# A change to a kernel

A Trainium2 kernel in raw Bass. Each change is traced through the code before it is run; then its result is given, and at the end why.

## The inputs

The reference program's inputs, by name, type and shape:

~~~text
x: float32 [2, 1024, 256]
ctx_1024: float32 [2, 64, 256]
mask_Bx1x1xS2_ff0: float32 [2, 1, 1, 64]
L0_attn_fwd_norm: float32 [256]
L0_attn_fwd_inproj: float32 [1024, 256]
L0_attn_fwd_convw: float32 [512, 4]
L0_attn_fwd_convb: float32 [512]
L0_attn_fwd_xproj: float32 [96, 512]
L0_attn_fwd_dtw: float32 [512, 64]
L0_attn_fwd_dtb: float32 [512]
L0_attn_fwd_Alog: float32 [512, 16]
L0_attn_fwd_Dp: float32 [512]
L0_attn_fwd_outproj: float32 [256, 512]
L0_attn_bwd_norm: float32 [256]
L0_attn_bwd_inproj: float32 [1024, 256]
L0_attn_bwd_convw: float32 [512, 4]
L0_attn_bwd_convb: float32 [512]
L0_attn_bwd_xproj: float32 [96, 512]
L0_attn_bwd_dtw: float32 [512, 64]
L0_attn_bwd_dtb: float32 [512]
L0_attn_bwd_Alog: float32 [512, 16]
L0_attn_bwd_Dp: float32 [512]
L0_attn_bwd_outproj: float32 [256, 512]
L0_attn_normf: float32 [256]
L0_xattn_Wq: float32 [256, 256]
L0_xattn_Wk: float32 [256, 256]
L0_xattn_Wv: float32 [256, 256]
L0_xattn_Wo: float32 [256, 256]
L0_ffn_ln1_g: float32 [256]
L0_ffn_ln1_b: float32 [256]
L0_ffn_ln2_g: float32 [256]
L0_ffn_ln2_b: float32 [256]
L0_ffn_w_qkv: float32 [256, 768]
L0_ffn_w_o: float32 [256, 256]
L0_ffn_w_gate: float32 [256, 8]
L0_ffn_w1: float32 [8, 256, 1024]
L0_ffn_b1: float32 [8, 1024]
L0_ffn_w2: float32 [8, 1024, 256]
L0_ffn_b2: float32 [8, 256]
L1_attn_norm_w: float32 [256]
L1_attn_in_proj_w: float32 [1024, 256]
L1_attn_conv_w: float32 [512, 1, 4]
L1_attn_conv_b: float32 [512]
L1_attn_x_proj_w: float32 [48, 512]
L1_attn_dt_proj_w: float32 [512, 16]
L1_attn_dt_proj_b: float32 [512]
L1_attn_A_log: float32 [512, 16]
L1_attn_D: float32 [512]
L1_attn_out_proj_w: float32 [256, 512]
L1_xattn_Wq: float32 [256, 256]
L1_xattn_bq: float32 [256]
L1_xattn_Wk: float32 [256, 256]
L1_xattn_bk: float32 [256]
L1_xattn_Wv: float32 [256, 256]
L1_xattn_bv: float32 [256]
L1_xattn_Wo: float32 [256, 256]
L1_xattn_bo: float32 [256]
L1_ffn_cn_w1: float32 [256, 256]
L1_ffn_cn_b1: float32 [256]
L1_ffn_cn_w2: float32 [256, 128]
L1_ffn_cn_b2: float32 [128]
L1_ffn_cn_w3: float32 [128, 64]
L1_ffn_cn_b3: float32 [64]
L1_ffn_cn_w4: float32 [64, 1]
L1_ffn_cn_b4: float32 [1]
L1_ffn_gc_w1: float32 [256, 128]
L1_ffn_gc_b1: float32 [128]
L1_ffn_gc_w2: float32 [128, 64]
L1_ffn_gc_b2: float32 [64]
L1_ffn_gc_w3: float32 [64, 1]
L1_ffn_gc_b3: float32 [1]
L1_ffn_adaptive_range: float32 [1]
~~~

## The kernel

This version passes the check below. Parts that the changes do not touch are left out, as marked.

~~~python
from contextlib import ExitStack
import concourse.bass as bass
from concourse import mybir
F32 = mybir.dt.float32
BF16 = mybir.dt.bfloat16
ACT = mybir.ActivationFunctionType
ALU = mybir.AluOpType
AX = mybir.AxisListType
P = 128
B, S, D = 2, 1024, 256
T = B * S
KD = D // P
CH = 512
NCH = T // CH
BCH = S // CH
EI = 512
EB = EI // P
NS = 16
# ... lines 19 to 21 left out
EPS = 1e-5
class Core:
    def __init__(self, nc, ctx, dram):
        self.nc, self.ctx, self.dram = nc, ctx, dram
# ... lines 26 to 29 left out
class Scope:
    def __init__(self, core):
        self.core, self.stack = core, ExitStack()
# ... lines 33 to 40 left out
        core = self.core
# ... lines 42 to 45 left out
        for sem in self.sems:
            core.nc.gpsimd.sem_clear(sem)
        core.cleared += self.sems
    def sb(self, name, shape, dt=F32):
        return self.stack.enter_context(self.core.nc.sbuf_tensor(self.tag + name, shape, dt))
    def psum(self, name, shape, dt=F32):
        return self.stack.enter_context(self.core.nc.psum_tensor(self.tag + name, shape, dt))
    def sem(self, name):
        self.sems.append(self.core.nc.alloc_semaphore(self.tag + name))
        return self.sems[-1]
# ... lines 56 to 62 left out
def start(core, consts):
    nc = core.nc
    with core.scope() as s:
        ident, ones = consts["ident"], consts["ones"]
# ... lines 67 to 87 left out
def norm(core, consts, src, dst, center, weight=None, bias=None, add_to=None, prefetch=()):
    with core.scope() as s:
        psum = s.psum("stat", [P, 2 * NCH, CH])
# ... lines 91 to 160 left out
        def _(act):
# ... lines 162 to 166 left out
            for c in range(NCH):
                act.wait_ge(var_ready, c + 1)
                act.activation(rstd[:, c, :], psum[:, c + NCH, :], ACT.Ln, bias=consts["eps"][:, 0:1])\
                   .then_inc(log_ready, 1)
            for c in range(NCH):
                act.wait_ge(log_ready, c + 1)
# ... lines 173 to 179 stand in the diff
    return units - lent(units)
def mixers(core, consts, xn, res, x, runs, post, source=None):
    dram = core.dram
    CHUNKS = [(r, b, c) for r in range(len(runs)) for b in range(B) for c in range(BCH)]
    NC = len(CHUNKS)
    PER_RUN = B * BCH
    steps = runs[0][2]
    with core.scope() as s:
        w_in = s.sb("w_in", [P, KD, 2 * EI])
        w_x = s.sb("w_x", [P, EB, XD])
        w_dt = s.sb("w_dt", [steps, EI])
        w_out = s.sb("w_out", [P, EB, D])
        taps = s.sb("taps", [P, EB * TAPS, P])
        cols = [s.sb(f"cols{r}", [P, 3, EB]) for r in range(len(runs))]
        a_neg = [s.sb(f"a_neg{r}", [P, EB * NS]) for r in range(len(runs))]
        in_x_loaded, in_z_loaded, x_loaded, dt_loaded, out_loaded, taps_loaded, small_loaded = (
            s.sem("in_x_loaded"), s.sem("in_z_loaded"), s.sem("x_loaded"), s.sem("dt_loaded"), s.sem("out_loaded"),
# ... lines 197 to 203 stand in the diff
        relu = pad[:, :, 0:CH]
        bc = s.sb("bc", [P, 2 * NS, CH])
        dbu = s.sb("dbu", [P, TERMS, CH])
        hc = s.sb("hc", [P, PRODUCTS, CH])
        y = [dx[:, p, 0:KD, :] for p in range(2)]
# ... lines 209 to 221 stand in the diff
        ln_log, rms_log, ln_rstd_ready, rms_rstd_ready = (s.sem("ln_log"), s.sem("rms_log"), s.sem("ln_rstd_ready"),
                                                          s.sem("rms_rstd_ready"))
        xn_ready, res_ready = s.sem("xn_ready"), s.sem("res_ready")
        work_ready = [s.sem("work_ready0"), s.sem("work_ready1")]
        work_free = [s.sem("work_free0"), s.sem("work_free1")]
        a_ready, x_scaled, z_scaled, front = s.sem("a_ready"), s.sem("x_scaled"), s.sem("z_scaled"), s.sem("front")
        u_ready, gate_ready, soft_step, soft_ready = (s.sem("u_ready"), s.sem("gate_ready"), s.sem("soft_step"),
                                                      s.sem("soft_ready"))
        dt_ready, dx_ready, stored = s.sem("dt_ready"), s.sem("dx_ready"), s.sem("stored")
# ... lines 231 to 267 stand in the diff
            r, b, c = CHUNKS[g]
            if not runs[r][3]:
                return t[:, k, (b * BCH + c) * CH:(b * BCH + c + 1) * CH]
# ... lines 271 to 273 left out
        def _(sp):
            def reload(w, tile_part, key, loaded):
                sp.wait_ge(work_ready[w % 2], w // 2 + 1)
                sp.dma_start(tile_part, key).then_inc(loaded, 16)
            def store_rows(g):
                w = tile["rows", g, 0]
                sp.wait_ge(work_free[w % 2], w // 2 + 1)
# ... lines 281 to 288 left out
            sp.dma_start(w_in[:, :, 0:EI], dram[f"{first}_in"][:, :, 0:EI]).then_inc(in_x_loaded, 16)
            sp.dma_start(taps[:], dram[f"{first}_taps"]).then_inc(taps_loaded, 16)
            for r, run in enumerate(runs):
                sp.dma_start(cols[r][:], dram[f"{run[0]}_cols"]).then_inc(small_loaded, 16)
                sp.dma_start(a_neg[r][:], dram[f"{run[0]}_alog"]).then_inc(small_loaded, 16)
            sp.dma_start(w_x[:], dram[f"{first}_x"]).then_inc(x_loaded, 16)
            sp.dma_start(w_dt[:], dram[f"{first}_dt"]).then_inc(dt_loaded, 16)
            sp.dma_start(w_in[:, :, EI:2 * EI], dram[f"{first}_in"][:, :, EI:2 * EI]).then_inc(in_z_loaded, 16)
            sp.dma_start(w_out[:], dram[f"{first}_out"]).then_inc(out_loaded, 16)
            store_rows(0)
            for n in range(0, NS, 2):
                spread(0, n)
            for g in range(NC):
                if g + 2 < NC and (g + 2) % PER_RUN == 0:
                    name = runs[CHUNKS[g + 2][0]][0]
# ... lines 304 to 316 stand in the diff
                if g + 1 < NC:
                    for n in range(0, NS, 2):
                        sp.wait_ge(product_ready, own((g + 1) * UNITS - NS + n + 2))
                        spread(g + 1, n)
        @block.tensor
        def _(pe):
            def mean(c):
                if source is not None:
# ... lines 325 to 347 left out
            def conv(g, m, j):
                w, source = tile["conv", g, m], tile["x", g, m]
# ... lines 350 to 356 left out
            def in_z(g, m, k):
                w = tile["gate", g, m]
                if k == 0:
                    pe.wait_ge(z_scaled, KD * (CHUNKS[g][0] + 1))
                    pe.wait_ge(work_free[w % 2], w // 2)
                mm = pe.matmul(bank(w), w_in[:, k, EI + m * P:EI + (m + 1) * P], tokens(xn, k, g),
                               start=(k == 0), stop=(k == KD - 1))
                if k == KD - 1:
                    mm.then_inc(work_ready[w % 2], 1)
            def rows(g, k):
                w = tile["rows", g, 0]
                if k == 0:
                    pe.wait_ge(x_loaded, 16 * (CHUNKS[g][0] + 1))
                    if g:
                        pe.wait_ge(u_ready, g)
                    else:
                        for source in (tile["conv", 0, EB - 2], tile["conv", 0, EB - 1]):
                            pe.wait_ge(work_free[source % 2], source // 2 + 1)
                    pe.wait_ge(work_free[w % 2], w // 2)
                mm = pe.matmul(bank(w)[0:XD], w_x[:, k, :], u[:, g % 2, k, :], start=(k == 0), stop=(k == EB - 1))
                if k == EB - 1:
                    mm.then_inc(work_ready[w % 2], 1)
            def steps_of(g, m):
                w, source = tile["dt", g, m], tile["rows", g, 0]
                if m == 0:
                    pe.wait_ge(dt_loaded, 16 * (CHUNKS[g][0] + 1))
                    pe.wait_ge(work_free[source % 2], source // 2 + 1)
                pe.wait_ge(work_free[w % 2], w // 2)
                pe.matmul(bank(w), w_dt[:, m * P:(m + 1) * P], xd[0:steps, :], start=True, stop=True)\
                  .then_inc(work_ready[w % 2], 1)
            def total(g, i):
# ... lines 388 to 402 stand in the diff
                    pe.wait_ge(out_loaded, 16 * (CHUNKS[g][0] + 1))
                    pe.wait_ge(y_ready, EB * (g + 1))
                    pe.wait_ge(work_free[w % 2], w // 2)
                mm = pe.matmul(bank(w), w_out[:, k, m * P:(m + 1) * P], dx[:, g % 2, k, :], start=(k == 0), stop=(k == EB - 1))
                if k == EB - 1:
                    mm.then_inc(work_ready[w % 2], 1)
            def var(g, k):
                w = tile["var", g, 0]
                if k == 0:
                    pe.wait_ge(squared, g + 1)
                    pe.wait_ge(work_free[w % 2], w // 2)
                mm = pe.matmul(bank(w), consts["ones"][:], square[g % 2][:, k, :], start=(k == 0), stop=(k == KD - 1))
                if k == KD - 1:
                    mm.then_inc(work_ready[w % 2], 1)
# ... lines 417 to 423 left out
            for m in range(EB):
                for j in range(TAPS):
                    conv(0, m, j)
            variance(1)
            mean(3)
            for k in range(EB):
                rows(0, k)
            for m in range(EB):
                steps_of(0, m)
# ... lines 433 to 438 stand in the diff
                for i in range(UNITS):
# ... lines 440 to 457 stand in the diff
            if post is not None:
                for k in range(KD):
                    var(NC - 1, k)
        @block.vector
        def _(dve):
            def scan(g, i):
                unit = g * UNITS + i
                begin = 0.0 if CHUNKS[g][2] == 0 else state[:, i:i + 1]
                if CHUNKS[g][2] and i == 0:
                    dve.wait_ge(kept, (g + 1) // 2 * (UNITS // 2))
                    dve.wait_ge(kept_lent, (g + 1) // 2 * sum(LENT))
# ... lines 469 to 477 stand in the diff
                dve.wait_ge(scanned, unit + 1)
                at = unit % SCANS
                if LENT[i - 1]:
                    dve.tensor_copy(state[:, i:i + 1], psum[:, at, CH - 1:CH]).then_inc(kept, 1)
                else:
                    dve.tensor_copy(state[:, i - 1:i + 1].unsqueeze(2), psum[:, at - 1:at + 1, CH - 1:CH]).then_inc(kept, 1)
            def weigh(unit):
                n = unit % NS
                dve.wait_ge(scanned, unit + 1)
                if unit % UNITS < NS:
                    dve.wait_ge(row_loaded[n // 2], 16 * (unit // UNITS + 1))
                if unit >= PRODUCTS:
# ... lines 490 to 501 stand in the diff
                                  ALU.subtract).then_inc(ln_centered, 1)
            def scale_xn(c):
                dve.wait_ge(rms_rstd_ready, c + 1)
                dve.tensor_tensor(xn[:, :, at(c)], res[:, :, at(c)],
                                  rms_rstd[c % 2].unsqueeze(1).to_broadcast([P, KD, CH]), ALU.mult).then_inc(xn_ready, 1)
            def add_res(g, m):
                if m == 0 and g < NCH:
                    dve.wait_ge(res_ready, KD * (g + 1))
                for other in (tile["out", g, 0], tile["out", g, 1]):
                    dve.wait_ge(work_ready[other % 2], other // 2 + 1)
                w = tile["out", g, m]
                dve.tensor_tensor(y[g % 2][:, m, :], bank(w), tokens(res, m, g), ALU.add).then_inc(work_free[w % 2], 1)
            def scale_y(g, m):
                dve.wait_ge(rstd_ready, g + 1)
                dve.scalar_tensor_tensor(out=y[g % 2][:, m, :], in0=y[g % 2][:, m, :], scalar=post[:, m:m + 1], in1=rstd[g % 2],
                                         op0=ALU.mult, op1=ALU.mult).then_inc(normed, 1)
            center(0)
            center(1)
            scale_xn(0)
# ... lines 521 to 531 stand in the diff
                    unit = g * UNITS + i
                    if g == 0 and i in (4, 8):
                        scale_xn(KD + i // 4 - 1)
                    scan(g, i)
                    if CHUNKS[g][2] + 1 < BCH and i % 2:
# ... lines 537 to 554 stand in the diff
                for m in range(KD):
                    scale_y(NC - 1, m)
        @block.scalar
        def _(act):
# ... lines 559 to 563 left out
            def rms_of(c):
# ... lines 565 to 567 left out
                act.activation(rms_rstd[c % 2], stat(c, 1), ACT.Ln, bias=consts["eps"][:, 1:2], scale=1.0 + EPS)\
# ... lines 569 to 571 left out
            def ln_of(c):
                if c >= 2:
                    act.wait_ge(res_ready, KD * (c - 1))
                act.activation(ln_rstd[c % 2], stat(c, 1), ACT.Ln, bias=consts["eps"][:, 0:1]).then_inc(ln_log, 1)
                act.wait_ge(ln_log, c + 1)
                act.activation(ln_rstd[c % 2], ln_rstd[c % 2], ACT.Exp, scale=-0.5).then_inc(ln_rstd_ready, 1)
            def silu_conv(m):
                w = tile["conv", 0, m]
                act.wait_ge(work_ready[w % 2], w // 2 + 1)
                act.activation(u[:, 0, m, :], bank(w), ACT.Silu, bias=cols[0][:, 0, m:m + 1])\
                   .then_inc(work_free[w % 2], 1)
            def store_x(g, m):
                w = tile["x", g, m]
                if m == 0:
                    act.wait_ge(front, g + 1)
                act.wait_ge(work_ready[w % 2], w // 2 + 1)
# ... lines 588 to 595 stand in the diff
            def silu_u(g):
                for w in (tile["conv", g, EB - 2], tile["conv", g, EB - 1]):
                    act.wait_ge(work_free[w % 2], w // 2 + 1)
# ... lines 599 to 610 stand in the diff
                w = tile["rows", g, 0]
                if g:
                    act.wait_ge(stored, 16 * g)
                act.wait_ge(work_ready[w % 2], w // 2 + 1)
                act.activation(xd[:], bank(w)[0:XD], ACT.Copy).then_inc(work_free[w % 2], 1)
# ... lines 616 to 631 stand in the diff
                act.activation(square[g % 2], y[g % 2], ACT.Square).then_inc(squared, 1)
            def log_var(g):
                w = tile["var", g, 0]
                act.wait_ge(work_ready[w % 2], w // 2 + 1)
                act.activation(rstd[g % 2], bank(w), ACT.Ln, bias=consts["eps"][:, 0:1]).then_inc(work_free[w % 2], 1)
            def exp_var(g):
                w = tile["var", g, 0]
                act.wait_ge(work_free[w % 2], w // 2 + 1)
                act.activation(rstd[g % 2], rstd[g % 2], ACT.Exp, scale=-0.5).then_inc(rstd_ready, 1)
            def decay(g, i):
                unit = g * UNITS + i
                if i % NS == 0:
                    act.wait_ge(dt_ready, unit // NS + 1)
                if unit >= SCANS and LENT[(unit - SCANS) % UNITS]:
# ... lines 646 to 652 stand in the diff
            square_x(1)
            rms_of(0)
            ln_of(0)
            square_x(2)
            act.wait_ge(small_loaded, 32 * len(runs))
            for r in range(len(runs)):
                act.activation(a_neg[r][:], a_neg[r][:], ACT.Exp).then_inc(a_ready, 1)
            for r in range(len(runs)):
                act.wait_ge(a_ready, len(runs) + r)
                act.activation(a_neg[r][:], a_neg[r][:], ACT.Copy, scale=-1.0).then_inc(a_ready, 1)
# ... lines 663 to 671 left out
            for m in range(EB):
                store_steps(0, m)
# ... lines 674 to 677 left out
            act.wait_ge(a_ready, 2 * len(runs))
            for g in range(NC):
                for i in range(UNITS):
                    decay(g, i)
                    if g == 0 and i == 5:
                        rms_of(3)
# ... lines 684 to 711 stand in the diff
                square_y(NC - 1)
                log_var(NC - 1)
                exp_var(NC - 1)
        @block.gpsimd
        def _(pool):
            def scale_in(r, z, k):
                half = w_in[:, k, z * EI:(z + 1) * EI]
                pool.wait_ge((in_x_loaded, in_z_loaded)[z], 16 * (r + 1))
                pool.tensor_scalar(half, half, runs[r][1][:, k:k + 1], None, ALU.mult)\
                    .then_inc((x_scaled, z_scaled)[z], 1)
            def scale_res(c):
                pool.wait_ge(xn_ready, c + 1)
                pool.wait_ge(ln_rstd_ready, c + 1)
                for k in range(KD):
                    pool.tensor_tensor(res[:, k, at(c)], res[:, k, at(c)], ln_rstd[c % 2], ALU.mult).then_inc(res_ready, 1)
            def begin_pad(g):
                if g:
                    pool.wait_ge(dt_ready, EB * g)
                if CHUNKS[g][2] == 0:
                    pool.memset(pad[:, :, 0:TAPS - 1], 0.0).then_inc(front, 1)
# ... lines 732 to 739 stand in the diff
                elif g >= 2 and post is not None:
                    pool.wait_ge(normed, KD * (g - 1))
                elif g >= 2:
# ... lines 743 to 753 stand in the diff
                else:
                    w = tile["out", g, m]
                    pool.wait_ge(work_free[w % 2], w // 2 + 1)
                pool.tensor_tensor(tokens(x, m, g), tokens(x, m, g), y[g % 2][:, m, :], ALU.add).then_inc(x_added, 1)
            def term(g, i):
                unit = g * UNITS + i
                n = i % NS
                if n == 0:
                    pool.wait_ge(dx_ready, unit // NS + 1)
                if i < NS:
                    pool.wait_ge(row_loaded[n // 2], 16 * (g + 1))
                if unit >= TERMS:
                    pool.wait_ge(scanned, unit - TERMS + 1)
                pool.tensor_tensor(dbu[:, unit % TERMS, :], dx[:, g % 2, i // NS, :], bc[:, 2 * n, :], ALU.mult)\
                    .then_inc(dbu_ready, 1)
            def weigh_lent(unit):
                i = unit % UNITS
                pool.wait_ge(scanned, unit + 1)
# ... lines 772 to 784 stand in the diff
            for g in range(NC):
                for i in range(UNITS):
                    if g == 0 and i in (12, 18):
                        scale_res(KD + (i - 12) // 6)
# ... lines 789 to 812 stand in the diff
HD = D // H
SK = 64
QT = S // P
HB = P // HD
PAIRS = H // 2
def cross_attention(core, consts, name, x, causal):
    dram = core.dram
    with core.scope() as s:
        w = s.sb("w", [P, 4, KD, D])
        bias = s.sb("bias", [P, 3, KD])
# ... lines 823 to 842 left out
        SC, GB = 0, 4
# ... lines 844 to 896 left out
        def _(pe):
# ... lines 898 to 926 left out
            def var(c):
                if c < 2:
                    pe.wait_ge(squared, c + 1)
                    for k in range(KD):
                        mm = pe.matmul(stat_bank(c, 1), consts["ones"][:], square[:, c % 2, k, :],
                                       start=(k == 0), stop=(k == KD - 1))
                else:
                    pe.wait_ge(centered, c + 1)
                    pe.wait_ge(square_paired, c - 1)
                    mm = pe.matmul(stat_bank(c, 1), consts["ones"][:], pair[:, 1, :], start=True, stop=True)
                mm.then_inc(var_ready, 1)
# ... lines 938 to 950 left out
            def rows(c, i):
                b, n = c // BCH, c * TILES + i
                if i == 0:
                    pe.wait_ge(q_stored, KD * (c + 1))
                if n == 0:
                    pe.wait_ge(kd_ready, B * KD)
                    pe.wait_ge(k_stored, KD)
                    pe.wait_ge(vd_ready, B)
                if i < 2 and c:
                    pe.wait_ge(probs_ready, 4 * (c - 1) + 3 + i)
                if i >= 2:
                    pe.wait_ge(maxed, n - 1)
                late_here = causal and c % BCH == 0 and i == 0
                for hb in range(KD):
                    bank = banks[:, SC + 2 * (i % 2) + hb, :]
                    mm = pe.matmul(bank, q[:, hb, n * P:(n + 1) * P], kd[:, b, hb, :, :],
                                   start=True, stop=causal and not late_here)
                    if late_here:
                        pe.wait_ge(mask_ready, 1)
                        mm = pe.matmul(bank, consts["identb"][:], late[:, 0:SK].unsqueeze(1).to_broadcast([P, HB, SK]),
                                       start=False, stop=True)
                    if not causal:
                        if n == 0:
                            pe.wait_ge(mask_stored, 3 * 16)
                            pe.wait_ge(made, 3)
                        mm = pe.matmul(bank, ones3[:], maskb[:, b, :].unsqueeze(1).to_broadcast([3, HB, SK]),
                                       start=False, stop=True)
                mm.then_inc(scored, 1)
# ... lines 979 to 1034 left out
            def out(c):
                if c == 0:
                    pe.wait_ge(o_loaded, 16)
                pe.wait_ge(o_ready, KD * (c + 1))
                if c + 2 < NCH:
                    pe.wait_ge(q_stored, KD * (c + 3))
                for m in range(KD):
                    for k in range(KD):
                        mm = pe.matmul(banks[:, GB + m, :], w[:, 3, k, m * P:(m + 1) * P], o[:, c % 2, k, :],
                                       start=(k == 0), stop=(k == KD - 1))
                    mm.then_inc(out_ready, 1)
# ... lines 1046 to 1072 left out
        def _(dve):
# ... lines 1074 to 1078 left out
            def scale(c):
# ... lines 1080 to 1238 left out
        def _(pool):
# ... lines 1240 to 1256 left out
            def scale(c):
# ... lines 1258 to 1279 left out
WEIGHT_BANKS = (2, 3, 7)
E = 8
F = 1024
FB = F // P
def self_attention(core, consts, x, h, res, lns, zero):
    dram = core.dram
    with core.scope() as s:
# ... lines 1287 to 1331 left out
        UNITS = [(t, 0) for t in range(4)] + [(t, 1) for t in range(QT)]
# ... lines 1333 to 1395 left out
        def _(pe):
# ... lines 1397 to 1439 left out
            def max_tile(q, k):
# ... lines 1441 to 1451 left out
                bank = banks[:, i % 2, :]
# ... lines 1453 to 1466 left out
            def weight_tile(q, u, j):
# ... lines 1468 to 1480 left out
                bank = banks[:, WEIGHT_BANKS[i % len(WEIGHT_BANKS)], :]
# ... lines 1482 to 1543 left out
            for t in range(B * QT):
                bank = banks[:, t // 2 % 4, :]
# ... lines 1546 to 1670 left out
        def _(act):
# ... lines 1672 to 1676 left out
            def rstd_of(c):
# ... lines 1678 to 1680 left out
                act.activation(rstd[:, c % 2, 0, :], banks[:, VARS[c], :], ACT.Ln, bias=consts["eps"][:, 1:2],
                               scale=1.0 + EPS).then_inc(h_log, 1)
# ... lines 1683 to 1690 left out
            def split_qk(c, m):
# ... lines 1692 to 1695 left out
                act.activation(parts[:, c % 2, 0, m, :], banks[:, QK_BANKS[c][m], :], ACT.Copy,
                               scale=HD ** -0.5 if m < KD else 1.0).then_inc(split, 1)
# ... lines 1698 to 1788 left out
def experts(core, consts, h, res, x, xs_d, blank):
    dram = core.dram
    with core.scope() as s:
        NT = B * QT
        w_gate = s.sb("w_gate", [P, KD, E])
        b2 = s.sb("b2", [E, D])
        before = s.sb("before", [P, E, E])
# ... lines 1796 to 1802 left out
        shifted, prob, rank, kept, gate, picked, mask, count = (small[:, n] for n in range(8))
# ... lines 1804 to 1813 left out
        place = s.sb("place", [P, 2, NT], mybir.dt.int32)
# ... lines 1815 to 1834 left out
        loaded, step, exp_done, logits_ready = s.sem("loaded"), s.sem("step"), s.sem("exp_done"), s.sem("logits_ready")
        turned_ready, ht_ready = s.sem("turned_ready"), s.sem("ht_ready")
        mask_ready, counted, gate_ready, flat_ready, gate_stored = (
# ... lines 1838 to 1847 left out
        bias_ready, half_ready, y_ready, y_turned, added = (s.sem("bias_ready"), s.sem("half_ready"), s.sem("y_ready"),
# ... lines 1849 to 1883 left out
        def _(pe):
# ... lines 1885 to 1950 left out
            def bias(t2):
# ... lines 1952 to 2068 left out
        def _(act):
# ... lines 2070 to 2082 left out
            for b in range(NB):
                for f in range(FB):
# ... lines 2085 to 2088 left out
                    act.activation(hidden[:, b % 2, f, :], up[:, f, :], ACT.Gelu_apprx_tanh,
                                   bias=w1[:, b % 2, KD * F + f:KD * F + f + 1]).then_inc(hidden_ready, 1)
# ... lines 2091 to 2111 left out
def coupling(core, consts, r, x, out):
    dram = core.dram
    CYCLES = 3
    with core.scope() as s:
# ... lines 2116 to 2136 left out
        psum = s.psum("psum", [P, 8, CH])
        loaded, made, step = s.sem("loaded"), s.sem("made"), s.sem("step")
# ... lines 2139 to 2255 left out
        def _(dve):
            count = [1]
# ... lines 2258 to 2289 left out
def cols(a, n):
    return a.reshape(n, P).T
def rows(a):
    return a.reshape(-1, P, a.shape[-1]).transpose(1, 0, 2)
# ... lines 2294 to 2373 left out
def program(nc, dram, out, stages=range(6)):
    with ExitStack() as ctx:
        core = Core(nc, ctx, dram)
        def sb(name, shape, dt=F32):
            return ctx.enter_context(nc.sbuf_tensor(name, shape, dt))
        x = sb("x", [P, KD, T])
        consts = {"ident": sb("ident", [P, P]), "ones": sb("ones", [P, P]),
                  "eps": sb("eps", [P, 2]), "one": sb("one", [P, 1]), "norms": sb("norms", [P, 4, KD]), "identb": sb("identb", [P, P], BF16),
                  "head_mask": sb("head_mask", [P, HB]),
                  "pair_mask": sb("pair_mask", [P, 2])}
# ... lines 2384 to 2424 left out
    dram = {k: nc.dram_tensor(f"in_{k}", v.shape, mybir.dt.from_np(v.dtype), kind="ExternalInput").ap()
            for k, v in arrays.items()}
# ... lines 2427 to 2431 left out
~~~

## The check

Each version is built for the chip and then run in the instruction-level simulator with its race detector on. The run must end, and the outputs must be finite and agree with the reference within bounds. A version can fail by a data race, a semaphore race, a deadlock, NaN or inf, wrong values, a read of memory that it has not written, or a refusal by the build. The simulator fills memory that was never written with NaN and refuses most reads of bytes that still belong to an earlier tile.

## Change 1, to the kernel above

~~~diff
--- before.py
+++ after.py
@@ -173,7 +173,8 @@
                 act.activation(rstd[:, c, :], rstd[:, c, :], ACT.Exp, scale=-0.5).then_inc(rstd_ready, 1)
 UNITS = EB * NS
 SCANS, TERMS, PRODUCTS = 4, 3, 4
-LENT = [i < 3 * NS and i % 4 == 2 for i in range(UNITS)]
+LENT = [i < 3 * NS and i % NS in (2, 6, 8, 12, 14) for i in range(UNITS)]
+GATED, STEPS = 12, 6
 def lent(units):
     return units // UNITS * sum(LENT) + sum(LENT[:units % UNITS])
 def own(units):
@@ -197,7 +198,7 @@
             s.sem("taps_loaded"), s.sem("small_loaded"))
         first = runs[0][0]
         u = s.sb("u", [P, 2, EB, CH])
-        dt = s.sb("dt", [P, 2, EB, CH])
+        dt = s.sb("dt", [P, STEPS, CH])
         dx = s.sb("dx", [P, 2, EB, CH])
         gate = s.sb("gate", [P, EB, CH])
         pad = s.sb("pad", [P, EB, CH + TAPS - 1])
@@ -209,13 +210,14 @@
         square = [dx[:, p, KD:2 * KD, :] for p in range(2)]
         rstd = [dx[:, p, KD, :] for p in range(2)]
         xd = s.sb("xd", [XD, CH])
-        hs = s.sb("hs", [P, CH])
+        hs = s.sb("hs", [P, 2, CH])
+        skip_in = s.sb("skip_in", [P, EB, P])
         state = s.sb("state", [P, UNITS])
         psum = s.psum("psum", [P, 8, CH])
         rows_d = core.nc.dram_tensor(f"{first}_rows", (2, 2 * NS, CH), F32, kind="Internal").ap()
         squares = [dx[:, 1, KD * j:KD * j + KD, :] for j in range(2)]
-        ln_rstd = [gate[:, j, :] for j in range(2)]
-        rms_rstd = [gate[:, KD + j, :] for j in range(2)]
+        ln_rstd = [dt[:, EB + j, :] for j in range(2)]
+        rms_rstd = [u[:, 1, KD + j, :] for j in range(2)]
         source_loaded = [s.sem(f"source_loaded{c}") for c in range(NCH)]
         ln_mean, ln_centered, ln_squared, ln_var = (s.sem("ln_mean"), s.sem("ln_centered"), s.sem("ln_squared"),
                                                     s.sem("ln_var"))
@@ -231,37 +233,47 @@
         row_loaded = [s.sem(f"row_loaded{n}") for n in range(NS // 2)]
         decay_ready, dbu_ready, scanned, kept = (s.sem("decay_ready"), s.sem("dbu_ready"), s.sem("scanned"),
                                                  s.sem("kept"))
-        product_ready, product_used, y_read, y_ready = (s.sem("product_ready"), s.sem("product_used"),
-                                                        s.sem("y_read"), s.sem("y_ready"))
+        product_ready, product_used, skip_made, y_ready = (s.sem("product_ready"), s.sem("product_used"),
+                                                           s.sem("skip_made"), s.sem("y_ready"))
         product_lent, kept_lent = s.sem("product_lent"), s.sem("kept_lent")
         squared, rstd_ready, normed, x_added = (s.sem("squared"), s.sem("rstd_ready"), s.sem("normed"),
                                                 s.sem("x_added"))
         block = s.block()
         tile = {}
-        def place(kind, g, count):
-            for m in range(count):
+        def place(kind, g, which):
+            for m in which:
                 tile[kind, g, m] = len(tile)
-        for kind, count in (("x", EB), ("conv", EB), ("rows", 1), ("dt", EB)):
-            place(kind, 0, count)
-        place("x", 1, EB)
+        for kind, count in (("x", EB), ("conv", EB), ("rows", 1), ("dt", EB), ("gate", EB)):
+            place(kind, 0, range(count))
+        place("x", 1, range(EB))
         for g in range(NC + 1):
             if g + 1 < NC:
-                place("conv", g + 1, EB)
+                place("conv", g + 1, range(EB))
+            if 0 < g < NC:
+                place("gate", g, (EB - 1,))
             if g:
-                place("out", g - 1, KD)
+                place("out", g - 1, range(KD))
             if g + 1 < NC:
-                place("rows", g + 1, 1)
-                place("dt", g + 1, EB)
+                place("rows", g + 1, (0,))
+                place("gate", g + 1, (0,))
+                place("dt", g + 1, range(EB))
             if g and post is not None:
-                place("var", g - 1, 1)
-            if g < NC:
-                place("gate", g, EB)
+                place("var", g - 1, (0,))
+            if g + 1 < NC:
+                place("gate", g + 1, (1,))
             if g + 2 < NC:
-                place("x", g + 2, EB)
+                place("x", g + 2, range(EB))
+            if g + 1 < NC:
+                place("gate", g + 1, (2,))
         def bank(w):
             return psum[:, SCANS + 2 + w % 2, :]
         def at(c):
             return slice(c * CH, (c + 1) * CH)
+        def step(g, e):
+            return dt[:, (g * EB + e) % STEPS, :]
+        def steps2(g, half):
+            first_of = (g * EB + 2 * half) % STEPS
+            return dt[:, first_of:first_of + 2, :]
         def stat(c, var):
             return psum[:, SCANS + c % 2 if var else c, :]
         def tokens(t, k, g):
@@ -304,13 +316,14 @@
                     reload(tile["x", g + 1, EB - 1], w_in[:, :, 0:EI], dram[f"{name}_in"][:, :, 0:EI], in_x_loaded)
                     reload(tile["conv", g + 1, EB - 1], taps[:], dram[f"{name}_taps"], taps_loaded)
                     reload(tile["rows", g + 1, 0], w_x[:], dram[f"{name}_x"], x_loaded)
+                if g + 1 < NC and (g + 1) % PER_RUN == 0:
+                    name = runs[CHUNKS[g + 1][0]][0]
+                    reload(tile["gate", g, EB - 1], w_in[:, :, EI:2 * EI], dram[f"{name}_in"][:, :, EI:2 * EI], in_z_loaded)
                 if g + 1 < NC:
                     store_rows(g + 1)
                 if g + 2 < NC and (g + 2) % PER_RUN == 0:
+                    name = runs[CHUNKS[g + 2][0]][0]
                     reload(tile["dt", g + 1, EB - 1], w_dt[:], dram[f"{name}_dt"], dt_loaded)
-                if g + 1 < NC and (g + 1) % PER_RUN == 0:
-                    name = runs[CHUNKS[g + 1][0]][0]
-                    reload(tile["gate", g, EB - 1], w_in[:, :, EI:2 * EI], dram[f"{name}_in"][:, :, EI:2 * EI], in_z_loaded)
                 if g and g % PER_RUN == 0:
                     name = runs[CHUNKS[g][0]][0]
                     reload(tile["out", g - 1, KD - 1], w_out[:], dram[f"{name}_out"], out_loaded)
@@ -388,15 +401,20 @@
                 unit = g * UNITS + i
                 block_no, n = unit // NS, unit % NS
                 if n == 0 and block_no >= 2:
-                    pe.wait_ge(y_read, block_no - 1)
+                    pe.wait_ge(y_ready, block_no - 1)
                 elif n == 0:
                     pe.wait_ge(ln_log, block_no + 3)
+                if i == 0:
+                    pe.wait_ge(skip_made, (CHUNKS[g][0] + 1) * EB)
+                if n == 0:
+                    pe.matmul(psum[:, SCANS + block_no % 2, :], skip_in[:, i // NS, :],
+                              u[:, g % 2, i // NS, :], start=True, stop=False)
                 if LENT[i]:
                     pe.wait_ge(product_lent, lent(unit + 1))
                 else:
                     pe.wait_ge(product_ready, own(unit + 1))
                 pe.matmul(psum[:, SCANS + block_no % 2, :], consts["ident"][:], hc[:, unit % PRODUCTS, :],
-                          start=(n == 0), stop=(n == NS - 1)).then_inc(product_used, 1)
+                          start=False, stop=(n == NS - 1)).then_inc(product_used, 1)
             def out(g, m, k):
                 w = tile["out", g, m]
                 if k == 0:
@@ -433,6 +451,9 @@
             variance(2)
             for m in range(EB):
                 for k in range(KD):
+                    in_z(0, m, k)
+            for m in range(EB):
+                for k in range(KD):
                     in_x(1, m, k)
             variance(3)
             for g in range(NC):
@@ -440,18 +461,24 @@
                     total(g, i)
                     if g + 1 < NC and i < 16:
                         conv(g + 1, i // TAPS, i % TAPS)
-                    if g and 16 <= i < 24:
-                        out(g - 1, (i - 16) // EB, i % EB)
-                    if g + 1 < NC and 24 <= i < 28:
-                        rows(g + 1, i - 24)
-                    if g + 1 < NC and i in (30, 31, 34, 35):
-                        steps_of(g + 1, (30, 31, 34, 35).index(i))
-                    if g and post is not None and 36 <= i < 38:
-                        var(g - 1, i - 36)
-                    if i in (38, 39) or 42 <= i < 48:
-                        in_z(g, (38, 42, 44, 46).index(i - i % KD), i % KD)
+                    if g and i in (16, 17):
+                        in_z(g, EB - 1, i - 16)
+                    if g and 18 <= i < 26:
+                        out(g - 1, (i - 18) // EB, (i - 18) % EB)
+                    if g + 1 < NC and 26 <= i < 30:
+                        rows(g + 1, i - 26)
+                    if g + 1 < NC and i in (30, 31):
+                        in_z(g + 1, 0, i - 30)
+                    if g + 1 < NC and i in (32, 33, 36, 37):
+                        steps_of(g + 1, (32, 33, 36, 37).index(i))
+                    if g and post is not None and 38 <= i < 40:
+                        var(g - 1, i - 38)
+                    if g + 1 < NC and i in (46, 47):
+                        in_z(g + 1, 1, i - 46)
                     if g + 2 < NC and 50 <= i < 58:
                         in_x(g + 2, (i - 50) // KD, i % KD)
+                    if g + 1 < NC and i in (62, 63):
+                        in_z(g + 1, 2, i - 62)
             for m in range(KD):
                 for k in range(EB):
                     out(NC - 1, m, k)
@@ -469,9 +496,9 @@
                 dve.wait_ge(decay_ready, unit + 1)
                 dve.wait_ge(dbu_ready, unit + 1)
                 h = psum[:, unit % SCANS, :]
-                if LENT[i] and lent(unit):
-                    dve.wait_ge(product_lent, lent(unit))
-                dve.tensor_tensor_scan(hs[:] if LENT[i] else h, h, dbu[:, unit % TERMS, :], begin, ALU.mult, ALU.add)\
+                if LENT[i] and lent(unit) > 1:
+                    dve.wait_ge(product_lent, lent(unit) - 1)
+                dve.tensor_tensor_scan(hs[:, lent(unit) % 2, :] if LENT[i] else h, h, dbu[:, unit % TERMS, :], begin, ALU.mult, ALU.add)\
                    .then_inc(scanned, 1)
             def keep(g, i):
                 unit = g * UNITS + i
@@ -490,12 +517,16 @@
                     dve.wait_ge(product_used, unit - PRODUCTS + 1)
                 dve.tensor_tensor(hc[:, unit % PRODUCTS, :], psum[:, unit % SCANS, :], bc[:, 2 * n + 1, :], ALU.mult)\
                    .then_inc(product_ready, 1)
-            def skip(block_no):
+            def times_gate(block_no):
                 g, e = block_no // EB, block_no % EB
                 dve.wait_ge(product_used, NS * (block_no + 1))
-                dve.scalar_tensor_tensor(out=dx[:, g % 2, e, :], in0=u[:, g % 2, e, :],
-                                         scalar=cols[CHUNKS[g][0]][:, 2, e:e + 1], in1=psum[:, SCANS + block_no % 2, :],
-                                         op0=ALU.mult, op1=ALU.add).then_inc(y_read, 1)
+                dve.wait_ge(gate_ready, g + 1)
+                dve.tensor_tensor(dx[:, g % 2, e, :], psum[:, SCANS + block_no % 2, :], gate[:, e, :], ALU.mult)\
+                   .then_inc(y_ready, 1)
+            def keep_gate(m):
+                w = tile["gate", 0, m]
+                dve.wait_ge(work_ready[w % 2], w // 2 + 1)
+                dve.tensor_copy(gate[:, m, :], bank(w)).then_inc(work_free[w % 2], 1)
             def center(c):
                 dve.wait_ge(ln_mean, c + 1)
                 dve.tensor_tensor(res[:, :, at(c)], x[:, :, at(c)], stat(c, 0).unsqueeze(1).to_broadcast([P, KD, CH]),
@@ -521,11 +552,15 @@
             center(2)
             scale_xn(1)
             center(3)
-            dve.wait_ge(soft_ready, 1)
+            for m in range(2):
+                keep_gate(m)
             for e in range(EB):
-                dve.tensor_tensor(dt[:, 0, e, :], dt[:, 0, e, :], relu[:, e, :], ALU.add).then_inc(dt_ready, 1)
+                dve.wait_ge(soft_ready, e // 2 + 1)
+                dve.tensor_tensor(step(0, e), step(0, e), relu[:, e, :], ALU.add).then_inc(dt_ready, 1)
                 dve.wait_ge(dt_ready, e + 1)
-                dve.tensor_tensor(dx[:, 0, e, :], dt[:, 0, e, :], u[:, 0, e, :], ALU.mult).then_inc(dx_ready, 1)
+                dve.tensor_tensor(dx[:, 0, e, :], step(0, e), u[:, 0, e, :], ALU.mult).then_inc(dx_ready, 1)
+                if e < 2:
+                    keep_gate(2 + e)
             dve.wait_ge(small_loaded, 32 * len(runs))
             for g in range(NC):
                 for i in range(UNITS):
@@ -537,18 +572,14 @@
                         keep(g, i)
                     if unit and not LENT[(unit - 1) % UNITS]:
                         weigh(unit - 1)
-                    if i % NS == 3 and unit >= NS:
-                        skip(unit // NS - 1)
-                    if g and i == 26:
-                        add_res(g - 1, 0)
-                    if g and i == 27:
-                        add_res(g - 1, 1)
-                    if g and post is not None and i == 46:
-                        scale_y(g - 1, 0)
-                    if g and post is not None and i == 47:
-                        scale_y(g - 1, 1)
+                    if i % NS == GATED and unit >= NS:
+                        times_gate(unit // NS - 1)
+                    if g and i in (29, 30):
+                        add_res(g - 1, i - 29)
+                    if g and post is not None and i in (48, 49):
+                        scale_y(g - 1, i - 48)
             weigh(NC * UNITS - 1)
-            skip(NC * EB - 1)
+            times_gate(NC * EB - 1)
             for m in range(KD):
                 add_res(NC - 1, m)
             if post is not None:
@@ -588,8 +619,8 @@
                 act.activation(pad[:, m, TAPS - 1:TAPS - 1 + CH], bank(w), ACT.Copy).then_inc(work_free[w % 2], 1)
             def store_conv(g, m):
                 w = tile["conv", g, m]
-                if m == 0 and g >= 2:
-                    act.wait_ge(y_read, EB * (g - 1))
+                if g >= 2:
+                    act.wait_ge(y_ready, EB * (g - 2) + m + 1)
                 act.wait_ge(work_ready[w % 2], w // 2 + 1)
                 act.activation(u[:, g % 2, m, :], bank(w), ACT.Identity, bias=cols[CHUNKS[g][0]][:, 0, m:m + 1])\
                    .then_inc(work_free[w % 2], 1)
@@ -599,12 +630,11 @@
                 act.activation(u[:, g % 2, :, :], u[:, g % 2, :, :], ACT.Silu).then_inc(u_ready, 1)
             def store_gate(g, m):
                 w = tile["gate", g, m]
-                if m == 0 and g:
-                    act.wait_ge(y_ready, EB * g)
+                act.wait_ge(y_ready, EB * (g - 1) + m + 1)
                 act.wait_ge(work_ready[w % 2], w // 2 + 1)
                 act.activation(gate[:, m, :], bank(w), ACT.Copy).then_inc(work_free[w % 2], 1)
             def silu_gate(g):
-                for w in (tile["gate", g, EB - 2], tile["gate", g, EB - 1]):
+                for w in (tile["gate", g, m] for m in range(EB)):
                     act.wait_ge(work_free[w % 2], w // 2 + 1)
                 act.activation(gate[:], gate[:], ACT.Silu).then_inc(gate_ready, 1)
             def store_rows(g):
@@ -616,16 +646,18 @@
             def store_steps(g, m):
                 w, bias = tile["dt", g, m], cols[CHUNKS[g][0]][:, 1, m:m + 1]
                 act.wait_ge(work_ready[w % 2], w // 2 + 1)
-                act.activation(dt[:, g % 2, m, :], bank(w), ACT.Abs, bias=bias)
+                act.activation(step(g, m), bank(w), ACT.Abs, bias=bias)
                 act.activation(relu[:, m, :], bank(w), ACT.Relu, bias=bias).then_inc(work_free[w % 2], 1)
             def soft_exp(g):
                 for w in (tile["dt", g, EB - 2], tile["dt", g, EB - 1]):
                     act.wait_ge(work_free[w % 2], w // 2 + 1)
-                act.activation(dt[:, g % 2, :, :], dt[:, g % 2, :, :], ACT.Exp, scale=-1.0).then_inc(soft_step, 1)
+                for half in range(2):
+                    act.activation(steps2(g, half), steps2(g, half), ACT.Exp, scale=-1.0).then_inc(soft_step, 1)
             def soft_log(g):
-                act.wait_ge(soft_step, g + 1)
-                act.activation(dt[:, g % 2, :, :], dt[:, g % 2, :, :], ACT.Ln, bias=consts["one"][:, 0:1])\
-                   .then_inc(soft_ready, 1)
+                for half in range(2):
+                    act.wait_ge(soft_step, 2 * g + half + 1)
+                    act.activation(steps2(g, half), steps2(g, half), ACT.Ln, bias=consts["one"][:, 0:1])\
+                       .then_inc(soft_ready, 1)
             def square_y(g):
                 for w in (tile["out", g, 0], tile["out", g, 1]):
                     act.wait_ge(work_free[w % 2], w // 2 + 1)
@@ -646,7 +678,7 @@
                     act.wait_ge(scanned, unit - SCANS + 1)
                 elif unit >= SCANS:
                     act.wait_ge(product_ready, own(unit - SCANS + 1))
-                act.activation(psum[:, unit % SCANS, :], dt[:, g % 2, i // NS, :], ACT.Exp,
+                act.activation(psum[:, unit % SCANS, :], step(g, i // NS), ACT.Exp,
                                scale=a_neg[CHUNKS[g][0]][:, i:i + 1]).then_inc(decay_ready, 1)
             act.preload_act_table_set("natural_log_exp_and_others")
             square_x(0)
@@ -684,28 +716,34 @@
                         ln_of(3)
                     if g == 0 and i < EB:
                         store_x(1, i)
+                    if g and i == 3:
+                        store_gate(g, 2)
                     if g + 1 < NC and i in (9, 13, 17, 21):
                         store_conv(g + 1, i // 4 - 2)
-                    if g + 1 < NC and i == 22:
+                    if g and i == 22:
+                        store_gate(g, EB - 1)
+                    if i == 23:
+                        silu_gate(g)
+                    if g + 1 < NC and i == 23:
                         silu_u(g + 1)
-                    if g and post is not None and i == 32:
+                    if g and post is not None and i == 34:
                         square_y(g - 1)
-                    if g + 1 < NC and i == 33:
+                    if g + 1 < NC and i == 35:
                         store_rows(g + 1)
-                    if g + 1 < NC and i in (36, 37, 40, 41):
-                        store_steps(g + 1, (36, 37, 40, 41).index(i))
-                    if g + 1 < NC and i == 42:
+                    if g + 1 < NC and i == 36:
+                        store_gate(g + 1, 0)
+                    if g + 1 < NC and i in (38, 39, 42, 43):
+                        store_steps(g + 1, (38, 39, 42, 43).index(i))
+                    if g + 1 < NC and i == 44:
                         soft_exp(g + 1)
-                    if g and post is not None and i == 44:
+                    if g and post is not None and i == 46:
                         log_var(g - 1)
-                    if g + 1 < NC and i == 44:
+                    if g + 1 < NC and i == 46:
                         soft_log(g + 1)
-                    if g and post is not None and i == 44:
+                    if g and post is not None and i == 46:
                         exp_var(g - 1)
-                    if i in (46, 49, 51, 53):
-                        store_gate(g, (46, 49, 51, 53).index(i))
-                    if i == 55:
-                        silu_gate(g)
+                    if g + 1 < NC and i == 51:
+                        store_gate(g + 1, 1)
                     if g + 2 < NC and i in (57, 59, 61, 63):
                         store_x(g + 2, (i - 57) // 2)
             if post is not None:
@@ -732,8 +770,8 @@
                 else:
                     pool.tensor_copy(pad[:, :, 0:TAPS - 1], pad[:, :, CH:CH + TAPS - 1]).then_inc(front, 1)
             def add_relu(g, e):
-                pool.wait_ge(soft_ready, g + 1)
-                pool.tensor_tensor(dt[:, g % 2, e, :], dt[:, g % 2, e, :], relu[:, e, :], ALU.add).then_inc(dt_ready, 1)
+                pool.wait_ge(soft_ready, 2 * g + e // 2 + 1)
+                pool.tensor_tensor(step(g, e), step(g, e), relu[:, e, :], ALU.add).then_inc(dt_ready, 1)
             def times_u(g, e):
                 if g >= 2 and e < KD:
                     pool.wait_ge(x_added, KD * (g - 1))
@@ -743,11 +781,12 @@
                     w = tile["out", g - 2, KD - 1]
                     pool.wait_ge(work_ready[w % 2], w // 2 + 1)
                 pool.wait_ge(dt_ready, EB * g + e + 1)
-                pool.tensor_tensor(dx[:, g % 2, e, :], dt[:, g % 2, e, :], u[:, g % 2, e, :], ALU.mult).then_inc(dx_ready, 1)
-            def times_gate(g, e):
-                pool.wait_ge(y_read, EB * g + e + 1)
-                pool.wait_ge(gate_ready, g + 1)
-                pool.tensor_tensor(dx[:, g % 2, e, :], dx[:, g % 2, e, :], gate[:, e, :], ALU.mult).then_inc(y_ready, 1)
+                pool.tensor_tensor(dx[:, g % 2, e, :], step(g, e), u[:, g % 2, e, :], ALU.mult).then_inc(dx_ready, 1)
+            def make_skip(r, e):
+                if r and e == 0:
+                    pool.wait_ge(product_used, r * PER_RUN * UNITS - NS + 1)
+                pool.tensor_scalar(skip_in[:, e, :], consts["ident"][:], cols[r][:, 2, e:e + 1], None, ALU.mult)\
+                    .then_inc(skip_made, 1)
             def add_x(g, m):
                 if post is not None:
                     pool.wait_ge(normed, KD * g + m + 1)
@@ -772,13 +811,16 @@
                 if unit >= PRODUCTS:
                     pool.wait_ge(product_used, unit - PRODUCTS + 1)
                 if CHUNKS[unit // UNITS][2] + 1 < BCH:
-                    pool.tensor_copy(state[:, i:i + 1], hs[:, CH - 1:CH]).then_inc(kept_lent, 1)
-                pool.tensor_tensor(hc[:, unit % PRODUCTS, :], hs[:], bc[:, 2 * (i % NS) + 1, :], ALU.mult)\
+                    pool.tensor_copy(state[:, i:i + 1], hs[:, lent(unit) % 2, CH - 1:CH]).then_inc(kept_lent, 1)
+                pool.tensor_tensor(hc[:, unit % PRODUCTS, :], hs[:, lent(unit) % 2, :], bc[:, 2 * (i % NS) + 1, :], ALU.mult)\
                     .then_inc(product_lent, 1)
             begin_pad(0)
             for z in range(2):
                 for k in range(KD):
                     scale_in(0, z, k)
+            pool.wait_ge(small_loaded, 32 * len(runs))
+            for e in range(EB):
+                make_skip(0, e)
             scale_res(0)
             scale_res(1)
             begin_pad(1)
@@ -789,24 +831,23 @@
                     if i >= TERMS and LENT[i - TERMS]:
                         weigh_lent(g * UNITS + i - TERMS)
                     term(g, i)
-                    if g and i in (3, 5, 7, 9):
-                        times_gate(g - 1, (i - 3) // 2)
                     if g + 2 < NC and (g + 2) % PER_RUN == 0 and i in (20, 22):
                         scale_in(CHUNKS[g + 2][0], 0, (i - 20) // 2)
-                    if g + 1 < NC and i in (47, 48, 50, 51):
-                        add_relu(g + 1, (47, 48, 50, 51).index(i))
-                    if g + 2 < NC and i == 52:
+                    if g + 1 < NC and (g + 1) % PER_RUN == 0 and i in (25, 27):
+                        scale_in(CHUNKS[g + 1][0], 1, (i - 25) // 2)
+                    if g + 1 < NC and 49 <= i < 53:
+                        add_relu(g + 1, i - 49)
+                    if g + 2 < NC and i == 53:
                         begin_pad(g + 2)
-                    if g + 1 < NC and i in (53, 54):
-                        times_u(g + 1, i - 51)
+                    if g + 1 < NC and i in (54, 55):
+                        times_u(g + 1, i - 52)
                     if g and i in (56, 57):
                         add_x(g - 1, i - 56)
                     if g + 1 < NC and i in (59, 61):
                         times_u(g + 1, (i - 59) // 2)
-                    if g and g % PER_RUN == 0 and i in (11, 13):
-                        scale_in(CHUNKS[g][0], 1, (i - 11) // 2)
-            for e in range(EB):
-                times_gate(NC - 1, e)
+                    if g + 1 < NC and (g + 1) % PER_RUN == 0 and i == 62:
+                        for e in range(EB):
+                            make_skip(CHUNKS[g + 1][0], e)
             for m in range(KD):
                 add_x(NC - 1, m)
 H = 16
~~~

### Trace

1. Hunks in order.
 - `LENT` is now offsets 2, 6, 8, 12, 14 of the first three blocks (15 units per chunk).
 - `dt` becomes six slots. `hs` gets two slots, and `skip_in` is new.
 - `ln_rstd` moves to dt slots 4 and 5, `rms_rstd` to u[:,1,2..3].
 - `y_read` goes and `skip_made` comes. The tile order is rebuilt.
 - SP's z reload moves earlier.
 - `total` opens each block with a skip matmul. `in_z` is spread over the chunk.
 - DVE gains `times_gate` and `keep_gate`. ACT and Pool positions move.
 - `soft_step` and `soft_ready` count two per chunk. `make_skip` is new on Pool.

2. Space. dt goes from 2·4·512·4 = 16384 to 6·512·4 = 12288 bytes, which is −4096. hs adds 2048 and skip_in adds 4·128·4 = 2048. The net is 0 bytes, and one semaphore is swapped for one.

3. Is the work-bank order still PE's order?
 - Prologue tiles: x0 0–3, conv0 4–7, rows0 8, dt0 9–12, gate0 13–16, x1 17–20. PE issues conv, rows, steps_of, in_z(0), in_x(1), the same order.
 - Chunk 0: conv1 21–24, rows1 25, gate(1,0) 26, dt1 27–30, gate(1,1) 31, x2 32–35, gate(1,2) 36.
 - Chunk 1 with post: conv2 37–40, gate(1,3) 41, out0 42–43, rows2 44, gate(2,0) 45, dt2 46–49, var0 50, gate(2,1) 51, x3 52–55, gate(2,2) 56.
 - PE's indices 0–15, 16–17, 18–25, 26–29, 30–31, 32–37, 38–39, 46–47, 50–57, 62–63 give exactly that. `pe.wait_ge(work_free[w % 2], w // 2)` also orders increments by different engines.

4. Can PE stall on a consumer that needs PE?
 - Tile 41 at i=16 needs conv 39, freed by ACT at i=17. decay(17) needs the product of 13, whose `weigh` needs product_used 10; PE has 17.
 - rows 44 at i=26 needs tile 42, freed by `add_res` at DVE i=29. The nearest own product is weigh(27), needing 24; 28 is lent.
 - dt 46 at i=32 needs rows, freed by ACT at 35; product 31 needs product_used 28.
 - dt 47 at 33 needs gate 45, freed at 36; product 32 needs 29.
 - var at 38 needs dt 48, freed at 42. decay(41) needs weigh(37), which needs 34; PE has 39.
 - x 53 at 52 needs gate 51, freed at 51; product 47 needs 44.
 - x 54 and 55 need frees at 57 and 59; products 53 and 55 need 50 and 52.
 - conv m=1 of the next chunk needs gate(g+1,2), freed at i=3; weigh of unit 63 needs 60. No cycle.

5. Prologue. `keep_gate(0)` and `keep_gate(1)` follow `center(3)`, whose mean(3) PE issues before in_z(0). in_z(0,2) and (0,3) need tiles 13 and 14 free, given by those copies. `keep_gate(2 + e)` then frees 15 and 16 for in_x(1). ACT lines 674–677 are left out. soft_log(0) needs steps_of(0), which PE issues before in_z. variance(2) also precedes in_z.

6. Lent units: does hs get overwritten early? The k-th lent scan waits for product_lent k−1, so the product of k−2 has finished; that product follows the Pool state copy in each core's stream. Unit 14 (k=4) waits for 8's product, issued at Pool i=11. Lent units are even, so `keep`'s `LENT[i - 1]` test covers them. The last is 46, weighed at i=49 inside the chunk. hc slots are guarded by product_used on both engines.

7. dt slots.
 - g=0 uses 0–3, g=1 uses 4,5,0,1, g=2 uses 2,3,4,5, g=3 uses 0–3. Every first_of is even, so pairs never cross the end.
 - store_steps(1,2) and (1,3) overwrite slots 0 and 1 at ACT i=42, 43. Their last decays are 15 and 31. decay(42) waits `scanned` 39, which implies them. For g≥1 the readers `times_u(g,0..1)` precede terms of those blocks.
 - Slots 4 and 5 hold ln_rstd until scale_res(3) on Pool at i=18. ACT writes them at i=38 and 39, after waiting on scans whose dbu came from later Pool terms. Ordered.

8. rms_rstd in u[:,1,2..3]. The last reads are scale_xn(2) and (3) at DVE i=4, 8. store_conv(1,2) and (1,3) write there at ACT i=17, 21; decay(17) needs product_ready for unit 13, from DVE after i=8. This closes.

9. Skip matmul.
 - It runs before any product wait, so bank 4 is written earlier than before. Block 0 waits ln_log 3, block 1 waits 4. ln_of(2) is the visible last reader if rms_of precedes it, as the printed orders for chunks 0 and 3 show; the order for 2 is left out.
 - Later blocks wait `y_ready, block_no - 1`, which is times_gate(block−2) having read the bank.
 - start=True clears only this bank, and the identity products follow with start=False, so they add. The Trainium skill's PSUM page states that rule.
 - u is ready: rows(g) already waited for it. store_conv(g,m) waits `EB * (g - 2) + m + 1`, after the gated block that read u.

10. `make_skip(1,…)` waits product_used 4·64−16+1 = 241, so total(240) is done. The skip matmul of block 15 precedes it on PE, and matmuls complete in program order by the skill's TensorE page. PE at g=4, i=0 waits skip_made 8. The first four wait small_loaded.

11. Gate.
 - `times_gate(4g)` at DVE i=28 needs gate_ready g+1 from ACT i=23, which needs gate(g,3) at 22.
 - store_gate(g+1,0) at 36, (g+1,1) at 51, (g+1,2) at next 3 and (g+1,3) at next 22 wait for gated blocks at DVE 28, 44, 60 and next 12. Each is earlier.
 - `silu_gate` waits for all four frees, so chunk 0's DVE copies are covered.
 - times_gate writes dx only after 16 products of its block, so Pool's term reads are over. It has one PSUM input.

12. Run change. At SP g=3 the z reload waits for gate(3,3), PE i=17. Pool scales at i=25, 27, and in_z(4,0) at i=30 waits z_scaled 4. SP reaches it after product_ready for chunk 2. Nothing before PE i=17 needs Pool past term 17, so Pool's block at 25 ends.

13. Remaining moves. add_relu at 49 needs soft_ready `2 * g + e // 2 + 1`, signalled at ACT 46. begin_pad at 53 follows all four. times_u at 54 and 55 needs normed from DVE 48, 49; at 59 and 61 it follows add_x. Spread's wait ends with own units of block 3, past lent 46.

14. Weighing. No fault was found. The riskiest access is the skip matmul's early write into banks 4 and 5, closed by `pe.wait_ge(ln_log, block_no + 3)` and `pe.wait_ge(y_ready, block_no - 1)`. The forecast is a pass, with residual doubt in the hidden prologue lines.

Verdict before the run: it passes the check (chance of passing: 88 in 100).

### Result

The version passed the check. It also gave the right result on a Trainium2 chip.

## Why change 1 passed

A near version failed with a data race:

~~~text
RaceCondition: Single-core race (core 0)
WRITE(s3_gate) without proper synchronization with prior op READ(s3_gate) which is Pool instruction #19, but this WRITE is only synchronized with Pool instructions through #13.
Prior Instruction I-7201 :  PL TensorTensor out=[dt.float32@s2_res_set+2048:[[4096, 128], [1, 512]]] in=[dt.float32@s2_res_set+2048:[[4096, 128], [1, 512]], dt.float32@s3_gate_set:[[2048, 128], [1, 512]]] op=AluOpType.mult  update:S[s3_res_ready]++1
Current Instruction I-2163 : DVE TensorCopy wait:S[s3_work_ready1]>=7 out=[dt.float32@s3_gate_set:[[2048, 128], [1, 512]]] in=[dt.float32@s3_psum_set+3584:[[4096, 128], [1, 512]]]  update:S[s3_work_free1]++1
~~~

From that version to this one:

~~~diff
--- before.py
+++ after.py
@@ -217,6 +217,6 @@
         rows_d = core.nc.dram_tensor(f"{first}_rows", (2, 2 * NS, CH), F32, kind="Internal").ap()
         squares = [dx[:, 1, KD * j:KD * j + KD, :] for j in range(2)]
-        ln_rstd = [gate[:, j, :] for j in range(2)]
-        rms_rstd = [gate[:, KD + j, :] for j in range(2)]
+        ln_rstd = [dt[:, EB + j, :] for j in range(2)]
+        rms_rstd = [u[:, 1, KD + j, :] for j in range(2)]
         source_loaded = [s.sem(f"source_loaded{c}") for c in range(NCH)]
         ln_mean, ln_centered, ln_squared, ln_var = (s.sem("ln_mean"), s.sem("ln_centered"), s.sem("ln_squared"),
@@ -620,6 +620,6 @@
             def store_conv(g, m):
                 w = tile["conv", g, m]
-                if m == 0 and g >= 2:
-                    act.wait_ge(y_ready, EB * (g - 1))
+                if g >= 2:
+                    act.wait_ge(y_ready, EB * (g - 2) + m + 1)
                 act.wait_ge(work_ready[w % 2], w // 2 + 1)
                 act.activation(u[:, g % 2, m, :], bank(w), ACT.Identity, bias=cols[CHUNKS[g][0]][:, 0, m:m + 1])\
~~~

The change's easiest break is the prologue's scratch. `keep_gate(0)` now writes `gate[:, 0, :]` before the chunk loop, waiting only for `work_ready`, which follows PE's in_z and not Pool's `scale_res`.

In the near version `ln_rstd` was `gate[:, j, :]`. The message names the pair: Pool's multiply of res reads gate at offset 0, and I-2163 copies psum+3584, which is bank 7, into gate. Tile 13 is gate(0,0), so bank 7 and `S[s3_work_ready1]>=7` both match it. The read at res+2048 is c = 0, k = 1. DVE was synchronized only through Pool #13, while the read is #19.

The line that prevents this is `ln_rstd = [dt[:, EB + j, :] for j in range(2)]`, with `rms_rstd` moved to `u[:,1,2..3]`. Dt slots 4 and 5 are first rewritten by store_steps(1,0) and (1,1) at ACT i=38 and 39. `decay` at 38 waits `scanned` 35, hence Pool's term 34, which comes after scale_res(3) at i=18.

The u slots are rewritten at ACT i=17 and 21, after the product of unit 13, past scale_xn at DVE i=4 and 8.

The rule, from the message: a write needs a wait that covers the other engine's last read of those bytes.

The trace in hindsight. The forecast was right. Steps 7 and 8 decided it: they closed the two new homes of `ln_rstd` and `rms_rstd`, the place where the near version failed. The trace did not say why those buffers left `gate`, and named the skip matmul as riskiest instead. Step 12's bound is one short for in_z at PE i=17: total(17) is issued before it and needs weigh(17), which follows scan(18) and so needs Pool's term 18; that is still before Pool's wait at 25, so its conclusion holds. Step 5 rested on left-out ACT lines, and step 9 on the unseen place of rms_of(2). The simulator run settles both for the checker: no deadlock and no race on banks 4 and 5. The chip run separately gave the right result.

To carry over. When a change makes an engine fill a buffer earlier, list every alias still living in it and find the wait that covers each other engine's last read. If an alias moves, run the same test on its new home.
